# A change to a kernel

A Trainium2 kernel in raw Bass for eight cores. Each change is traced through the code before it is run; then its result is given, and at the end why.

## The inputs

From the reference program:

~~~python
kernel_name = 'mk_seq_postln_d1_jaxref_1024_f8151c'
def setup_inputs(seed: int = 0):
    np.random.seed(seed)
    _w = jnp.asarray
    def _L0_attn_setup():
        import jax, jax.numpy as jnp
        import numpy as np
        B, T = (4, 2048)
        D_MODEL = 1024
        N_HEADS = 8
        HEAD_DIM = 256
        KV_LRANK = 64
        def _orthogonalize_per_head(w):
            chunks = w.reshape(N_HEADS, HEAD_DIM, D_MODEL)
            def ns(m):
                A = m @ m.T
                Bm = 1.5 * jnp.eye(HEAD_DIM, dtype=m.dtype) - 0.5 * A
                return Bm @ m
            return jax.vmap(ns)(chunks).reshape(w.shape)
        key = jax.random.key(seed)
        ks = jax.random.split(key, 6)
        def lin(k, out_dim, in_dim):
            bound = 1.0 / np.sqrt(in_dim)
            return jax.random.uniform(k, (out_dim, in_dim), jnp.float32, -bound, bound)
        Wq = _orthogonalize_per_head(lin(ks[0], N_HEADS * HEAD_DIM, D_MODEL))
        return {'x': jax.random.normal(ks[1], (B, T, D_MODEL), jnp.float32), 'Wq': Wq, 'Wkv_down': lin(ks[2], KV_LRANK, D_MODEL), 'Wk_up': lin(ks[3], N_HEADS * HEAD_DIM, KV_LRANK), 'Wv_up': lin(ks[4], N_HEADS * HEAD_DIM, KV_LRANK), 'Wo': lin(ks[5], D_MODEL, N_HEADS * HEAD_DIM)}
    _L0_attn_in = _L0_attn_setup()
    def _L0_ffn_setup():
        import jax, jax.numpy as jnp
        import numpy as np
        LORA_DIM = 16
        LORA_TOKEN_INDEX = 1
        B, S, D, H = (4, 2048, 1024, 4096)
        key = jax.random.key(seed)
        ks = jax.random.split(key, 6)
        x = jax.random.normal(ks[0], (B, S, D), dtype=jnp.float32)
        W1 = jax.random.normal(ks[1], (H, D), dtype=jnp.float32) * 0.02
        b1 = jnp.zeros((H,), dtype=jnp.float32)
        W2 = jax.random.normal(ks[2], (D, H), dtype=jnp.float32) * 0.02
        b2 = jnp.zeros((D,), dtype=jnp.float32)
        scale = jnp.asarray(0.001, dtype=jnp.float32)
        return {'x': x, 'W1': W1, 'b1': b1, 'W2': W2, 'b2': b2, 'scale': scale}
    _L0_ffn_in = _L0_ffn_setup()
    _d = {
        "L0_attn_x": _L0_attn_in["x"],
        "L0_attn_Wq": _L0_attn_in["Wq"],
        "L0_attn_Wkv_down": _L0_attn_in["Wkv_down"],
        "L0_attn_Wk_up": _L0_attn_in["Wk_up"],
        "L0_attn_Wv_up": _L0_attn_in["Wv_up"],
        "L0_attn_Wo": _L0_attn_in["Wo"],
        "L0_ffn_W1": _L0_ffn_in["W1"],
        "L0_ffn_b1": _L0_ffn_in["b1"],
        "L0_ffn_W2": _L0_ffn_in["W2"],
        "L0_ffn_b2": _L0_ffn_in["b2"],
        "L0_ffn_scale": _L0_ffn_in["scale"],
    }
    _x0 = _d["L0_attn_x"]
    _d["L0_attn_x"] = jax.random.normal(jax.random.fold_in(jax.random.key(seed), 1), (8, 2048, 1024), dtype=_x0.dtype)
    del _x0
    return _d
~~~

## The kernel

This version passes the check below. Parts that the changes do not touch are left out, as marked.

~~~python
import numpy as np
import concourse.bass as bass
import concourse.mybir as mybir
from concourse.bass_utils import run_bass_kernel_spmd
F32 = mybir.dt.float32
F32R = mybir.dt.float32r
BF16 = mybir.dt.bfloat16
AF = mybir.ActivationFunctionType
ALU = mybir.AluOpType
AX = mybir.AxisListType
D, T, H, LR, FF = 1024, 2048, 8, 64, 4096
DC = D // 128
QBS = 512
NQB = T // QBS
KC = T // 128
HCN = FF // 128
LN_EPS = 1e-5
U_CLAMP = 80.0
AL = 64.0
NU = 256
NM = 2 * HCN
NT = 32
HS = 5
def ge(e, sem, v):
    if v > 0:
        e.wait_ge(sem, v)
def u_on_act(n):
    return n % 8 in (0, 2, 3, 5, 6)
N_ACT_U = [sum(u_on_act(i) for i in range(n + 1)) for n in range(NU)]
N_DVE_U = [sum(not u_on_act(i) for i in range(n + 1)) for n in range(NU)]
ZB0 = [(0, 0), (0, 1), (0, 2), (0, 3), (1, 0), (1, 1), (1, 2), (1, 3), (2, 0), (2, 1), (3, 0), (3, 1),
       (2, 2), (2, 3), (3, 2), (3, 3)]
ZB1 = [(tq, cp) for tq in range(4) for cp in range(4)]
def build_nc():
    nc = bass.Bass("TRN2", target_bir_lowering=False, detect_race_conditions=False)
    def din(name, shape):
        return nc.dram_tensor(name, shape, F32, kind="ExternalInput").ap()
    xT = din("xT", [NQB, 128, DC, QBS])
    xtok = din("xtok", [T, D])
    wq = din("wq", [4, 128, 4, D])
    wku = din("wku", [128, 16, 128])
    wvu = din("wvu", [128, 16, 128])
    wkv = din("wkv", [128, DC, LR])
    wo = din("wo", [4, 128, 4, D])
    w1 = din("w1", [HCN, 128, DC, 128])
    w2 = din("w2", [8, 2, 128, 4, 512])
    b1c = din("b1c", [128, HCN])
    b2r = din("b2r", [1, D])
    scl = din("scl", [1, 1])
    out = nc.dram_tensor("out", [T, D], F32, kind="ExternalOutput").ap()
    z1d = nc.dram_tensor("z1d", [T, D], F32, kind="Internal").ap()
    evd = nc.dram_tensor("evd", [4, 4, 256], F32, kind="Internal").ap()
    base = 16640
    def at(name, shape, dt, off):
        return nc.alloc_sbuf_tensor_at(name, shape, dt, offset=base + off)
    idn = at("idn", [128, 128], F32, 0)
    b1s = at("b1s", [128, HCN], F32, 512)
    oddc = at("oddc", [128, DC, 8], F32, 640)
    z1cols = at("z1cols", [128, DC, 16], F32, 896)
    e1b = at("e1b", [128, 2, 128], F32, 1408)
    masks = at("masks", [128, 2, 128], BF16, 1408)
    bst = at("bst", [128, 8, 2, 6], F32, 2432)
    mv = at("mv", [128, 8, 2], F32, 2816)
    rsd = at("rsd", [128, 8], F32, 2880)
# ... lines 65 to 70 left out
    QS = at("QS", [128, NQB, H, QBS], F32R, 3584)
    WQ = at("WQ", [128, 2, 4, D], F32, 3584)
    AT = at("AT", [128, 4, D], F32, 36352)
    WKU = at("WKU", [128, 16, 128], F32, 52736)
    ZM = at("ZM", [128, 2, DC, 2, 512], F32R, 3584)
    KST = at("KST", [128, T], F32R, 69120)
    KVT = at("KVT", [128, KC, 2, 192], F32R, 77312)
    AM = at("AM", [128, 2, DC, 512], F32R, 101888)
    XM = at("XM", [128, 12, 2, 512], F32R, 134656)
    XR = at("XR", [128, 4, 2, 512], F32, 183808)
    KVS = at("KVS", [64, 2, 512], F32, 200192)
    WKV = at("WKV", [128, DC, LR], F32, 204288)
    WKM = at("WKM", [128, 2, DC, LR], F32R, 206336)
    SQK = at("SQK", [128, 2, 512], BF16, 200192)
    SQ = at("SQ", [128, 2, 512], BF16, 210432)
    KTD = at("KTD", [128, 512], F32, 134656)
    ET = at("ET", [128, 4, 1024], F32, 101888)
    EV = at("EV", [128, 4, 1024], F32R, 101888)
    EU = at("EU", [128, 3, 1024], F32R, 118272)
    DT = at("DT", [128, 512], F32, 130560)
    U32 = at("U32", [128, 512], F32, 132608)
    UM = at("UM", [128, 4, 2, 512], F32R, 134656)
    BT = at("BT", [128, 4, 2, D], F32R, 151040)
    XT = at("XT", [128, 4, D], F32, 183808)
    WO = at("WO", [128, 4, D], F32, 183808)
    ZS0 = at("ZS0", [128, 4, D], F32, 183808)
    WVU = at("WVU", [128, 16, 128], F32, 200192)
    HM = at("HM", [128, HS, 2, 1024], F32R, 69120)
    ZS1 = at("ZS1", [128, 2, D], F32, 69120 + 2 * 8192)
    W1R = [at("W1R0", [128, DC, 128], F32, 200192), at("W1R1", [128, DC, 128], F32, 110080)]
    W1M = [at("W1M0", [128, 2, DC, 128], F32R, 204288), at("W1M1", [128, 2, DC, 128], F32R, 114176)]
    W2R = at("W2R", [128, 4, 512], F32, 122368)
    E2 = at("E2", [128, 2, 512], F32, 130560)
    W2M = [at("W2M0", [128, 4, 2, 512], F32R, 134656), at("W2M1", [128, 4, 2, 512], F32R, 183808)]
    ACC = at("ACC", [128, 8, D], F32, 151040)
    S = [nc.alloc_psum_tensor("S0", [128, 1024], F32), nc.alloc_psum_tensor("S1", [128, 1024], F32)]
    P4 = [nc.alloc_psum_tensor(f"P{i}", [128, 512], F32) for i in range(4)]
    PU = P4[0:3]
    PY = P4[3]
    def sem(name):
        return nc.alloc_semaphore(name)
    s_c0, s_c1, s_wvu, s_wo, s_xt = sem("s_c0"), sem("s_c1"), sem("s_wvu"), sem("s_wo"), sem("s_xt")
    s_wq = [sem(f"s_wq{i}") for i in range(2)]
    s_x = [sem(f"s_x{i}") for i in range(4)]
    s_zst, s_evd = sem("s_zst"), sem("s_evd")
    s_out = [sem(f"s_out_{i}") for i in range(8)]
    s_zs0 = [sem(f"s_zs0_{i}") for i in range(2)]
    s_zs1 = sem("s_zs1")
    s_w1 = [sem(f"s_w1_{i}") for i in range(2)]
    s_w2 = [sem(f"s_w2_{i}") for i in range(4)]
    s_e2 = [sem(f"s_e2_{i}") for i in range(2)]
    s_acc = sem("s_acc")
    s_b2 = [sem(f"s_b2_{i}") for i in range(8)]
    pe_at, pe_tr, pe_kv, pe_kn, pe_kt, pe_q, pe_qn = (sem("pe_at"), sem("pe_tr"), sem("pe_kv"), sem("pe_kn"),
                                                     sem("pe_kt"), sem("pe_q"), sem("pe_qn"))
    pe_S, pe_pv, pe_bt, pe_y, pe_z1, pe_zb = (sem("pe_S"), sem("pe_pv"), sem("pe_bt"), sem("pe_y"),
                                             sem("pe_z1"), sem("pe_zb"))
    pe_F, pe_t = sem("pe_F"), sem("pe_t")
    a_at, a_au, a_xa, a_kst, a_kvs, a_sqk, a_qa, a_sqq = (sem("a_at"), sem("a_au"), sem("a_xa"), sem("a_kst"),
                                                        sem("a_kvs"), sem("a_sqk"), sem("a_qa"), sem("a_sqq"))
    a_wk, a_kt = sem("a_wk"), sem("a_kt")
    a_exp, a_eu, a_den, a_ua, a_btu, a_rs = (sem("a_exp"), sem("a_eu"), sem("a_den"), sem("a_ua"), sem("a_btu"),
                                            sem("a_rs"))
    a_za, a_gelu, a_ha, a_w1u, a_w2u, a_r2 = (sem("a_za"), sem("a_gelu"), sem("a_ha"), sem("a_w1u"), sem("a_w2u"),
                                             sem("a_r2"))
    v_wk, v_av, v_xq, v_kst, v_km, v_qq, v_qm, v_kt, v_nb = (sem("v_wk"), sem("v_av"), sem("v_xq"), sem("v_kst"),
                                                          sem("v_km"), sem("v_qq"), sem("v_qm"), sem("v_kt"),
                                                          sem("v_nb"))
    v_eu, v_ev, v_rc, v_u32, v_uq, v_btv, v_r1, v_st, v_z, v_zc = (
        sem("v_eu"), sem("v_ev"), sem("v_rc"), sem("v_u32"), sem("v_uq"), sem("v_btv"), sem("v_r1"), sem("v_st"),
        sem("v_z"), sem("v_zc"))
    v_zq, v_w1f, v_w1v, v_w2f, v_w2v, v_hq, v_add, v_s2, v_n2 = (
        sem("v_zq"), sem("v_w1f"), sem("v_w1v"), sem("v_w2f"), sem("v_w2v"), sem("v_hq"), sem("v_add"),
        sem("v_s2"), sem("v_n2"))
    g_c, g_idn = sem("g_c"), sem("g_idn")
    def f(ap):
        return ap.bitcast(F32)
    def xslot(tb, c):
        return (tb * DC + c) % 12
    def z_out(tq, cp, m):
        h, r = tq // 2, (tq % 2) * 256
        return ZM[:, h, 2 * cp:2 * cp + 2, m, r:r + 256]
    def pv_head(n):
        return n // 8
    def hd(i):
        return PU[i % 3]
    def sync_program(e):
        e.dma_start(out=WKU[:], in_=wku).then_inc(s_c0, 16)
        e.dma_start(out=WKV[:], in_=wkv).then_inc(s_c0, 16)
        def load_wq(p):
            for j in range(4):
                e.dma_start(out=WQ[:, p % 2, j, :], in_=wq[p, :, j, :]).then_inc(s_wq[p % 2], 16)
        def load_x(k):
            tb, j = divmod(k, 4)
            ge(e, v_xq, 2 * (k - 4) + 2)
            e.dma_start(out=XR[:, k % 4, :, :], in_=xT[tb, :, 2 * j:2 * j + 2, :]).then_inc(s_x[k % 4], 16)
        load_wq(0)
        load_wq(1)
        e.dma_start(out=b1s[:], in_=b1c).then_inc(s_c1, 16)
        e.dma_start(out=sclc[:], in_=bass.AP(tensor=scl.tensor, offset=scl.offset,
                                             ap=[[0, 128], [1, 1]])).then_inc(s_c1, 16)
        e.wait_ge(pe_at, 1)
        load_wq(2)
        for k in range(4):
            load_x(k)
        e.wait_ge(pe_at, 2)
        load_wq(3)
        for k in range(4, 16):
            load_x(k)
        e.wait_ge(pe_q, 16)
        e.wait_ge(pe_kt, 4)
        e.dma_start(out=WVU[:], in_=wvu).then_inc(s_wvu, 16)
        for p in range(4):
            if p == 0:
                e.wait_ge(v_xq, 32)
            else:
                e.wait_ge(pe_bt, 2 * p)
            for j in range(4):
                e.dma_start(out=WO[:, j, :], in_=wo[p, :, j, :]).then_inc(s_wo, 16)
        def load_xt(qi):
            for t in range(4):
                r = (qi * 4 + t) * 128
                e.dma_start(out=XT[:, t, :], in_=xtok[r:r + 128, :]).then_inc(s_xt, 16)
        e.wait_ge(pe_bt, 8)
        load_xt(0)
        e.wait_ge(s_zst, 64)
        e.wait_ge(pe_z1, 1)
        load_xt(1)
        def load_w1(m):
            hc = m % HCN
            s = m % 2
            if m == 0:
                e.wait_ge(pe_bt, 8)
                e.wait_ge(s_zst, 64)
            elif m == 1:
                e.wait_ge(pe_pv, 255)
            else:
                e.wait_ge(v_w1v, m - 1)
            e.dma_start(out=W1R[s][:], in_=w1[hc]).then_inc(s_w1[s], 16)
            tok = 1 + 2 * (hc // 8)
            src = z1d[tok:tok + 1, (hc % 8) * 128:(hc % 8 + 1) * 128]
            e.dma_start(out=e1b[:, s, :], in_=bass.AP(tensor=src.tensor, offset=src.offset,
                                                      ap=[[0, 128], [1, 128]])).then_inc(s_w1[s], 16)
        def load_w2(tau):
            g, half = divmod(tau % 16, 2)
            for k in range(4):
                if tau == 0:
                    if k == 0:
                        e.wait_ge(pe_pv, NU)
                else:
                    e.wait_ge(v_w2v, 4 * (tau - 1) + k + 1)
                e.dma_start(out=W2R[:, k, :], in_=w2[g, half, :, k, :]).then_inc(s_w2[k], 16)
        def load_e2(tau):
            g, half = divmod(tau % 16, 2)
            if tau < 2:
                e.wait_ge(v_uq, 16)
            else:
                e.wait_ge(v_w2f, 8 * (tau - 1))
            if tau == 0:
                e.wait_ge(s_evd, 256)
            for ii in range(2):
                src = evd[2 * half + ii, g // 2, :]
                e.dma_start(out=E2[:, tau % 2, ii * 256:(ii + 1) * 256],
                            in_=bass.AP(tensor=src.tensor, offset=src.offset,
                                        ap=[[0, 128], [1, 256]])).then_inc(s_e2[tau % 2], 16)
        load_w1(0)
        e.wait_ge(s_zst, 128)
        load_xt(2)
        e.wait_ge(s_zst, 192)
        for t in range(8):
            if t >= 4:
                e.wait_ge(pe_zb, 4 * (t // 2 - 1))
            e.dma_start(out=ZS0[:, t % 4, :], in_=z1d[t * 128:(t + 1) * 128, :]).then_inc(s_zs0[(t // 2) % 2], 16)
        load_w1(1)
        load_w2(0)
        e.wait_ge(pe_zb, 16)
        load_xt(3)
        load_e2(0)
        load_e2(1)
        load_w1(2)
        load_w1(3)
        load_w2(1)
        load_w1(4)
        load_w1(5)
        load_e2(2)
        load_w2(2)
        load_w1(6)
        for G in range(15):
            load_w1(4 * G + 7)
            if G < 14 and G != 7:
                load_w1(4 * G + 8)
            load_e2(2 * G + 3)
            load_w2(2 * G + 3)
            if G == 7:
                load_w1(4 * G + 8)
            if G < 14:
                load_e2(2 * G + 4)
                load_w2(2 * G + 4)
                load_w1(4 * G + 9)
                load_w1(4 * G + 10)
        for t in range(8):
            e.wait_ge(s_out[t], 32)
        e.nop()
    def tensor_program(e):
        def at_pair(p):
            e.wait_ge(s_wq[p % 2], 64 * (p // 2 + 1))
            if p == 0:
                e.wait_ge(s_c0, 32)
            ge(e, a_at, p - 1)
            for half in range(2):
                for j in range(4):
                    mm = e.matmul(S[p % 2][:, half * 512:(half + 1) * 512], WKU[:, 4 * p + j, :],
                                  WQ[:, p % 2, j, half * 512:(half + 1) * 512], start=(j == 0), stop=(j == 3))
            mm.then_inc(pe_at)
        def tr_pair(p):
            e.wait_ge(a_at, p + 1)
            if p == 0:
                e.wait_ge(g_idn, 2)
            for half in range(2):
                b = 2 * p + half
                ge(e, v_av, b - 1)
                for j in range(4):
                    c = 4 * half + j
                    mm = e.transpose(PU[b % 2][:, j * 128:(j + 1) * 128], AT[:, p, c * 128:(c + 1) * 128], idn[:])
                mm.then_inc(pe_tr)
# ... lines 296 to 334 left out
        def qn(n):
            e.wait_ge(a_sqq, n + 1)
            ge(e, v_qm, n)
            e.matmul(S[0][:, 0:512], masks[:, 0, :], SQ[:, n % 2, :], start=True, stop=True)
            e.matmul(S[0][:, 512:1024], masks[:, 1, :], SQ[:, n % 2, :], start=True, stop=True).then_inc(pe_qn)
# ... lines 340 to 357 left out
        def scores(n):
            qi, h, kk = n // 64, (n // 8) % 8, n % 8
            if n == 0:
                e.wait_ge(v_qm, 16)
                e.wait_ge(v_kst, 4)
                e.wait_ge(a_kst, 4)
                e.wait_ge(v_qq, 32)
            if n == 1:
                e.wait_ge(v_kt, 4)
                e.wait_ge(a_kt, 2)
            ge(e, a_exp, n - 1)
            for j in range(2):
                k0 = (2 * kk + j) * 128
                mm = e.matmul(S[n % 2][:, j * 512:(j + 1) * 512], KST[:, k0:k0 + 128], QS[:, qi, h, :],
                              start=True, stop=True)
            mm.then_inc(pe_S)
        def weighted(n):
            hi, kk = pv_head(n), n % 8
            o = 64 if hi % 2 == 0 else 0
            e.wait_ge(v_ev, n + 1)
            if u_on_act(n):
                e.wait_ge(a_eu, N_ACT_U[n])
            if n == 0:
                e.wait_ge(g_c, 6)
                e.wait_ge(v_kt, 4)
                e.wait_ge(a_kt, 2)
            if kk == 0 and hi >= 3:
                e.wait_ge(v_u32, 2 * ((hi - 3) // 2 + 1))
            for j in range(2):
                kc = 2 * kk + j
                e.matmul(hd(hi)[:], KVT[:, kc, 0, o:o + 128], EU[:, n % 3, j * 512:(j + 1) * 512],
                         start=(kc == 0), stop=False)
                mm = e.matmul(hd(hi)[:], KVT[:, kc, 1, o:o + 128], EV[:, n % 4, j * 512:(j + 1) * 512],
                              start=False, stop=(kc == KC - 1))
            mm.then_inc(pe_pv)
        def bt_half(p, half):
            i = 2 * p + half
            e.wait_ge(s_wo, 64 * (p + 1))
            if i == 0:
                e.wait_ge(s_wvu, 16)
            ge(e, v_btv, i)
            for j in range(4):
                mm = e.matmul(PY[:], WVU[:, 4 * p + j, :], WO[:, j, half * 512:(half + 1) * 512],
                              start=(j == 0), stop=(j == 3))
            mm.then_inc(pe_bt)
        def y_half(qi, j):
            t, half = divmod(j, 2)
            i = 8 * qi + j
            if j == 0:
                e.wait_ge(a_ua, 4 * (qi + 1))
                e.wait_ge(v_uq, 4 * (qi + 1))
                if qi == 0:
                    e.wait_ge(v_btv, 8)
                if qi == 2:
                    e.wait_ge(v_zc, 1)
                if qi == 3:
                    e.wait_ge(v_zq, 16)
            ge(e, v_r1, i)
            for p in range(4):
                e.matmul(PY[:], UM[:, p, 0, t * 128:(t + 1) * 128], BT[:, p, 0, half * 512:(half + 1) * 512],
                         start=(p == 0), stop=False)
                mm = e.matmul(PY[:], UM[:, p, 1, t * 128:(t + 1) * 128], BT[:, p, 1, half * 512:(half + 1) * 512],
                              start=False, stop=(p == 3))
            mm.then_inc(pe_y)
        def z1_cols():
            e.wait_ge(v_z, 1)
            e.wait_ge(v_r1, 8)
            for c in range(DC):
                mm = e.transpose(PY[:, c * 32:(c + 1) * 32], XT[0:32, 0, c * 128:(c + 1) * 128], idn[0:32, 0:32])
            mm.then_inc(pe_z1)
        def zb(b, j):
            i = 16 * b + j
            if b == 0:
                tq, cp = ZB0[j]
                bank = PY[:]
                if j == 0:
                    e.wait_ge(v_r1, 24)
                ge(e, v_zq, i)
                ge(e, a_za, i)
                if cp == 0:
                    e.wait_ge(s_zs0[tq % 2], 32 * (tq // 2 + 1))
                src = [ZS0[:, (2 * tq) % 4, :], ZS0[:, (2 * tq + 1) % 4, :]]
            else:
                tq, cp = ZB1[j]
                bank = S[(j // 2) % 2][:, (j % 2) * 512:(j % 2 + 1) * 512]
                if j < 4:
                    e.wait_ge(v_hq, HCN)
                    e.wait_ge(a_ha, HCN)
                else:
                    e.wait_ge(v_zq, i - 3)
                if cp == 0:
                    e.wait_ge(s_zs1, 32 * (tq + 1))
                src = [ZS1[:, 0, :], ZS1[:, 1, :]]
            for cc in range(2):
                for tt in range(2):
                    c = 2 * cp + cc
                    o = cc * 256 + tt * 128
                    mm = e.transpose(bank[:, o:o + 128], src[tt][:, c * 128:(c + 1) * 128], idn[:])
            mm.then_inc(pe_zb)
        def ffn1(m):
            b = m // HCN
            if m % HCN == 0:
                e.wait_ge(v_zq, 16 * (b + 1))
            e.wait_ge(v_w1v, m + 1)
            e.wait_ge(a_w1u, m + 1)
            if m >= 2:
                e.wait_ge(v_hq, m - 1)
                e.wait_ge(a_ha, m - 1)
            ps = S[m % 2]
            for c in range(DC):
                for k in range(2):
                    for half in range(2):
                        mm = e.matmul(ps[:, half * 512:(half + 1) * 512], W1M[m % 2][:, k, c, :],
                                      ZM[:, half, c, k, :], start=(c == 0 and k == 0),
                                      stop=(c == DC - 1 and k == 1))
            mm.then_inc(pe_F)
        def ffn2(tau, t):
            i = 8 * tau + t
            G = tau // 2
# ... lines 477 to 481 left out
            if i < 4:
                e.wait_ge(v_r1, 32)
                e.wait_ge(v_u32, 32)
            else:
                e.wait_ge(v_add, i - 3)
            ps = P4[i % 4]
            for k in range(4):
                hs = (4 * G + k) % HS
                e.matmul(ps[:], HM[:, hs, 0, t * 128:(t + 1) * 128], W2M[tau % 2][:, k, 0, :],
                         start=(k == 0), stop=False)
                mm = e.matmul(ps[:], HM[:, hs, 1, t * 128:(t + 1) * 128], W2M[tau % 2][:, k, 1, :],
                              start=False, stop=(k == 3))
            mm.then_inc(pe_t)
        scores(0)
        scores(1)
        for n in range(NU + 1):
            qi, u = divmod(n, 64)
            if n + 2 < NU:
                scores(n + 2)
            if n >= 1:
                weighted(n - 1)
            if qi == 0 and u >= 10 and (u - 10) % 12 in (0, 2) and u < 50:
                bt_half((u - 10) // 12, ((u - 10) % 12) // 2)
            if 1 <= qi <= 3 and 8 <= u <= 22 and u % 2 == 0:
                y_half(qi - 1, (u - 8) // 2)
            if qi == 1 and u == 32:
                z1_cols()
            if qi == 3 and 36 <= u <= 58 and u % 2 == 0:
                zb(0, (u - 36) // 2)
        for j in range(12, 16):
            zb(0, j)
        ffn1(0)
        ffn1(1)
        for j in range(8):
            y_half(3, j)
        ffn1(2)
        ffn1(3)
        for G in range(16):
            if G not in (7, 15):
                ffn1(4 * G + 4)
            for t in range(8):
                ffn2(2 * G, t)
                if G == 7 and t in (0, 1, 4, 5):
                    j = 4 * (t // 4) + 2 * (t % 4)
                    zb(1, j)
                    zb(1, j + 1)
            for t in range(8):
                ffn2(2 * G + 1, t)
                if G == 7 and t in (0, 1, 4, 5):
                    j = 8 + 4 * (t // 4) + 2 * (t % 4)
                    zb(1, j)
                    zb(1, j + 1)
            if G == 7:
                ffn1(32)
# ... lines 536 to 539 left out
    def vector_program(e):
        def stt_q(o, a, x):
            return e.scalar_tensor_tensor(o, f(a), -(AL - 1.0), x, op0=ALU.mult, op1=ALU.add)
        def stt_v(o, w, u):
            return e.scalar_tensor_tensor(o, w, AL, f(u), op0=ALU.mult, op1=ALU.subtract)
        def av(b):
            p, half = divmod(b, 2)
            e.wait_ge(a_au, b + 1)
            cs = slice(4 * half, 4 * half + 4)
            pc = slice(p * 128, (p + 1) * 128)
            stt_v(AM[:, 1, cs, pc], PU[b % 2][:].rearrange("p (a b) -> p a b", a=4),
                  AM[:, 0, cs, pc]).then_inc(v_av)
        def xq(tb, c):
            i = tb * DC + c
            e.wait_ge(a_xa, i + 1)
            s = xslot(tb, c)
            stt_q(XM[:, s, 1, :], XM[:, s, 0, :], XR[:, (i // 2) % 4, i % 2, :]).then_inc(v_xq)
        def kst_v(tb):
            e.wait_ge(a_sqk, tb + 1)
            ts = slice(tb * 512, (tb + 1) * 512)
            stt_v(KST[64:128, ts], PY[0:64, :], KST[0:64, ts]).then_inc(v_kst)
        def km(tb):
            e.wait_ge(pe_kn, tb + 1)
            e.reduce_max(kmx[:, tb:tb + 1], PU[2][:], axis=AX.X).then_inc(v_km)
        def kt(i):
# ... lines 565 to 570 left out
            ge(e, v_kt, 2 * i)
            e.tensor_sub(td, src, f(ka)).then_inc(v_kt)
            e.wait_ge(v_kt, 2 * i + 1)
            e.scalar_tensor_tensor(KVT[:, 8 * i:8 * i + 8, 1, 64:128], td, AL - 1.0, src,
                                   op0=ALU.mult, op1=ALU.add).then_inc(v_kt)
        def q_evac(n):
            tb, p = divmod(n, 4)
            e.wait_ge(a_sqq, n + 1)
            stt_q(QS[64:128, tb, 2 * p, :], QS[0:64, tb, 2 * p, :], PU[n % 2][0:64, :]).then_inc(v_qq)
            stt_q(QS[64:128, tb, 2 * p + 1, :], QS[0:64, tb, 2 * p + 1, :], PU[n % 2][64:128, :]).then_inc(v_qq)
        def qm(n):
            tb, p = divmod(n, 4)
            e.wait_ge(pe_qn, n + 1)
            e.reduce_max(qmx[:, 8 * tb + 2 * p:8 * tb + 2 * p + 2],
                         S[0][:].rearrange("p (a b) -> p a b", a=2), axis=AX.X).then_inc(v_qm)
# ... lines 586 to 594 left out
        for tb in range(NQB):
            kst_v(tb)
            for p in range(4):
                n = 4 * tb + p
                q_evac(n)
                if tb < 3 and p in (1, 3):
                    for c in range(4 if p == 3 else 0, 8 if p == 3 else 4):
                        xq(tb + 1, c)
                if p == 0:
# ... lines 604 to 614 left out
        e.wait_ge(v_nb, 2)
        e.tensor_scalar(nbias[:], nbias[:], U_CLAMP, -1.0, op0=ALU.min, op1=ALU.mult).then_inc(v_nb)
        def unit(n):
            x = ET[:, n % 4, :]
            if not u_on_act(n):
                e.wait_ge(a_exp, n + 1)
                ge(e, pe_pv, n - 2)
                e.tensor_scalar_mul(EU[:, n % 3, :], x, (AL - 1.0) / AL).then_inc(v_eu)
                e.wait_ge(v_eu, N_DVE_U[n])
            else:
                e.wait_ge(a_eu, N_ACT_U[n])
            e.tensor_sub(EV[:, n % 4, :], x, f(EU[:, n % 3, :])).then_inc(v_ev)
        def recip(P, k):
            if k == 0:
                e.wait_ge(a_den, 2 * P + 2)
            cs = slice(k * 128, (k + 1) * 128)
            e.reciprocal(DT[:, cs], DT[:, cs]).then_inc(v_rc)
        def u32(P):
            e.wait_ge(v_rc, 4 * P + 4)
            ge(e, a_ua, P)
            ge(e, v_uq, P)
            for h in range(2):
                ps = slice(h * 64, h * 64 + 64)
                e.tensor_mul(U32[ps, :], hd(2 * P + h)[ps, :], DT[ps, :]).then_inc(v_u32)
        def uq(P):
            e.wait_ge(a_ua, P + 1)
            stt_q(UM[:, P % 4, 1, :], UM[:, P % 4, 0, :], U32[:]).then_inc(v_uq)
        def epilogue(P, k):
            if 2 <= k <= 5:
                recip(P, k - 2)
            if k == 5:
                u32(P)
            if k == (8 if P % 4 == 0 else 6):
                uq(P)
        def btv(i):
            p, half = divmod(i, 2)
            e.wait_ge(a_btu, i + 1)
            hs = slice(half * 512, (half + 1) * 512)
            stt_v(BT[:, p, 1, hs], PY[:], BT[:, p, 0, hs]).then_inc(v_btv)
        def r1(qi, j):
            t, half = divmod(j, 2)
            i = 8 * qi + j
            hs = slice(half * 512, (half + 1) * 512)
            e.wait_ge(pe_y, i + 1)
            e.wait_ge(s_xt, 64 * (qi + 1))
            e.tensor_add(XT[:, t, hs], PY[:], XT[:, t, hs]).then_inc(v_r1)
            e.wait_ge(v_r1, i + 1)
            e.bn_stats(bst[:, t, half, :], XT[:, t, hs]).then_inc(v_st)
            if half == 1:
                e.wait_ge(v_st, 13 * qi + 3 * t + 2)
                e.bn_aggr(mv[:, t, :], bst[:, t, :, :]).then_inc(v_st)
        def var_eps(qi):
            e.wait_ge(v_st, 13 * qi + 12)
            e.tensor_scalar_add(rsd[:, 0:4], mv[:, 0:4, 1], LN_EPS).then_inc(v_st)
        def z_norm(qi, t):
            e.wait_ge(a_rs, 2 * (qi + 1))
            e.tensor_scalar(XT[:, t, :], XT[:, t, :], mv[:, t, 0:1], lnv[:, t:t + 1],
                            op0=ALU.subtract, op1=ALU.mult).then_inc(v_z)
        def z_cols():
            e.wait_ge(pe_z1, 1)
            e.wait_ge(s_c1, 32)
            e.tensor_scalar(oddc[:], PY[:, 0:256].rearrange("p (c t) -> p c t", c=8)[:, :, 2:18:2],
                            sclc[:], None, op0=ALU.mult).then_inc(v_zc)
        def zq(i):
            b, j = divmod(i, 16)
            tq, cp = (ZB0 if b == 0 else ZB1)[j]
            bank = PY[:] if b == 0 else S[(j // 2) % 2][:, (j % 2) * 512:(j % 2 + 1) * 512]
            e.wait_ge(a_za, i + 1)
            stt_q(z_out(tq, cp, 1), z_out(tq, cp, 0), bank.rearrange("p (a b) -> p a b", a=2)).then_inc(v_zq)
        def w1_fold(m):
            hc, s = m % HCN, m % 2
            e.wait_ge(s_w1[s], 32 * (m // 2 + 1))
            if m == 0:
                e.wait_ge(v_zc, 1)
            for c in range(DC):
                fold = e.scalar_tensor_tensor(W1R[s][:, c, :], e1b[:, s, :],
                                              oddc[:, c, hc // 8:hc // 8 + 1], W1R[s][:, c, :],
                                              op0=ALU.mult, op1=ALU.add)
            fold.then_inc(v_w1f)
        def w1_v(m):
            s = m % 2
            e.wait_ge(a_w1u, m + 1)
            stt_v(W1M[s][:, 1, :, :], W1R[s][:], W1M[s][:, 0, :, :]).then_inc(v_w1v)
        def w2_fold(tau, k):
# ... lines 699 to 703 left out
            for ii in range(2):
                cs = slice(ii * 256, (ii + 1) * 256)
                j = 4 + 2 * half + ii
                e.scalar_tensor_tensor(W2R[:, k, cs], E2[:, tau % 2, cs], oddc[:, hc % 8, j:j + 1],
                                       W2R[:, k, cs], op0=ALU.mult, op1=ALU.add).then_inc(v_w2f)
        def w2_v(tau, k):
            e.wait_ge(a_w2u, 4 * tau + k + 1)
            stt_v(W2M[tau % 2][:, k, 1, :], W2R[:, k, :], W2M[tau % 2][:, k, 0, :]).then_inc(v_w2v)
        def w2_prep(tau):
            w2_fold(tau, 0)
            w2_fold(tau, 1)
            w2_v(tau, 0)
            w2_fold(tau, 2)
            w2_v(tau, 1)
            w2_fold(tau, 3)
            w2_v(tau, 2)
            w2_v(tau, 3)
        def hq(m):
            s = m % HS
            e.wait_ge(a_ha, m + 1)
            stt_q(HM[:, s, 1, :], HM[:, s, 0, :], S[m % 2][:]).then_inc(v_hq)
        def add(tau, t):
            i = 8 * tau + t
            b, half = tau // 16, tau % 2
            hs = slice(half * 512, (half + 1) * 512)
            e.wait_ge(pe_t, i + 1)
            if tau % 16 < 2 and half == 0:
                e.wait_ge(s_b2[t], 16 * (b + 1))
            e.tensor_add(ACC[:, t, hs], P4[i % 4][:], ACC[:, t, hs]).then_inc(v_add)
        def stats2(b, t):
            e.wait_ge(v_add, 8 * (16 * b + 15) + t + 1)
            for half in range(2):
                e.bn_stats(bst[:, t, half, :], ACC[:, t, half * 512:(half + 1) * 512]).then_inc(v_s2)
            e.wait_ge(v_s2, 32 * b + 4 * t + 2)
            e.bn_aggr(mv[:, t, :], bst[:, t, :, :]).then_inc(v_s2)
            e.wait_ge(v_s2, 32 * b + 4 * t + 3)
            e.tensor_scalar_add(rsd[:, t:t + 1], mv[:, t, 1:2], LN_EPS).then_inc(v_s2)
        def norm2(b, t):
            e.wait_ge(a_r2, 2 if b == 0 else 2 + 2 * (t + 1))
            e.tensor_scalar(ACC[:, t, :], ACC[:, t, :], mv[:, t, 0:1], lnv[:, t:t + 1],
                            op0=ALU.subtract, op1=ALU.mult).then_inc(v_n2)
        e.wait_ge(v_nb, 3)
        for n in range(NU):
            qi, u = divmod(n, 64)
            unit(n)
            if n >= 16:
                epilogue(n // 16 - 1, n % 16)
            if qi == 0 and u >= 11 and (u - 11) % 12 in (0, 2) and u < 51:
                btv(2 * ((u - 11) // 12) + ((u - 11) % 12) // 2)
            if qi >= 1 and 9 <= u <= 23 and u % 2 == 1:
                r1(qi - 1, (u - 9) // 2)
            if qi >= 1 and u == 24:
                var_eps(qi - 1)
            if qi >= 1 and 27 <= u <= 30:
                z_norm(qi - 1, u - 27)
            if qi == 1 and u == 33:
                z_cols()
            if qi == 3 and u == 31:
                w1_fold(0)
            if qi == 3 and u == 33:
                w1_v(0)
            if qi == 3 and 37 <= u <= 59 and u % 2 == 1:
                zq((u - 37) // 2)
        for i in range(12, 16):
            zq(i)
        for k in range(2, 6):
            epilogue(15, k)
        w1_fold(1)
        epilogue(15, 6)
        w1_v(1)
        hq(0)
        w1_fold(2)
        for j in range(2):
            r1(3, j)
        w1_v(2)
        for j in range(2, 5):
            r1(3, j)
        hq(1)
        w1_fold(3)
        for j in range(5, 8):
            r1(3, j)
        w1_v(3)
        var_eps(3)
        w2_prep(0)
        for t in range(4):
            z_norm(3, t)
        hq(2)
        w1_fold(4)
# ... lines 792 to 867 left out
    def scalar_program(e):
        def scaled(o, x, s):
            return e.activation(out=o, in_=x, func=AF.Copy, scale=s)
        def at_copy(p):
            e.wait_ge(pe_at, p + 1)
            scaled(AT[:, p, :], S[p % 2][:], 1.0 / 16.0).then_inc(a_at)
        def au(b):
            p, half = divmod(b, 2)
            e.wait_ge(pe_tr, b + 1)
            scaled(AM[:, 0, 4 * half:4 * half + 4, p * 128:(p + 1) * 128],
                   PU[b % 2][:].rearrange("p (a b) -> p a b", a=4), AL - 1.0).then_inc(a_au)
        def xa(tb, c):
            i = tb * DC + c
            k = i // 2
            if i % 2 == 0:
                e.wait_ge(s_x[k % 4], 16 * (k // 4 + 1))
            if i >= 12:
                ptb = (i - 12) // DC
                e.wait_ge(pe_q, 4 * (ptb + 1))
            scaled(XM[:, xslot(tb, c), 0, :], XR[:, k % 4, i % 2, :], 1.0 / AL).then_inc(a_xa)
        def kv_evac(tb):
            e.wait_ge(pe_kv, tb + 1)
            scaled(KST[0:64, tb * 512:(tb + 1) * 512], PY[0:64, :], AL - 1.0).then_inc(a_kst)
            ge(e, pe_kt, tb - 1)
            scaled(KVS[:, tb % 2, :], PY[0:64, :], 1.0).then_inc(a_kvs)
            ge(e, pe_kn, tb - 1)
            e.activation(out=SQK[64:128, tb % 2, :], in_=PY[0:64, :], func=AF.Square).then_inc(a_sqk)
        def q_evac(n):
            tb, p = divmod(n, 4)
            e.wait_ge(pe_q, n + 1)
            if n == 0:
                e.wait_ge(pe_tr, 8)
            scaled(QS[0:64, tb, 2 * p, :], PU[n % 2][0:64, :], 1.0 / AL).then_inc(a_qa)
            scaled(QS[0:64, tb, 2 * p + 1, :], PU[n % 2][64:128, :], 1.0 / AL).then_inc(a_qa)
            ge(e, pe_qn, n - 1)
            e.activation(out=SQ[:, n % 2, :], in_=PU[n % 2][:], func=AF.Square).then_inc(a_sqq)
        def kt_a(i):
            e.wait_ge(pe_kt, 2 * i + 2)
            if i == 0:
                e.wait_ge(g_c, 6)
            scaled(KVT[:, 8 * i:8 * i + 8, 0, 64:128],
                   S[1][:, i * 512:(i + 1) * 512].rearrange("p (a b) -> p a b", a=8), 1.0).then_inc(a_kt)
        e.wait_ge(s_c0, 32)
        scaled(WKM[:, 0, :, :], WKV[:], AL - 1.0).then_inc(a_wk)
        at_copy(0)
        at_copy(1)
# ... lines 914 to 923 left out
        for tb in range(NQB):
            kv_evac(tb)
            for p in range(4):
                q_evac(4 * tb + p)
                if tb < 3 and p in (1, 3):
                    for c in range(4 if p == 3 else 0, 8 if p == 3 else 4):
                        xa(tb + 1, c)
        kt_a(0)
        kt_a(1)
        def exp(n):
            qi, h = n // 64, (n // 8) % 8
            e.wait_ge(pe_S, n + 1)
            ge(e, pe_pv, n - 3)
            if n == 0:
                e.wait_ge(v_nb, 3)
            e.activation(out=ET[:, n % 4, :], in_=S[n % 2][:], func=AF.Exp,
                         bias=nbias[:, 8 * qi + h:8 * qi + h + 1], scale=1.0).then_inc(a_exp)
        def eu(n):
            e.wait_ge(a_exp, n + 1)
            ge(e, pe_pv, n - 2)
            scaled(EU[:, n % 3, :], ET[:, n % 4, :], (AL - 1.0) / AL).then_inc(a_eu)
        def den(P, h):
            ge(e, v_u32, 2 * P)
            e.wait_ge(pe_pv, 16 * P + 8 * (h + 1))
            src = hd(2 * P + h)[64:128, :] if h == 0 else hd(2 * P + h)[0:64, :]
            scaled(DT[h * 64:h * 64 + 64, :], src, 1.0).then_inc(a_den)
        def ua(P):
            e.wait_ge(v_u32, 2 * P + 2)
            ge(e, pe_y, 8 * (P // 4))
            scaled(UM[:, P % 4, 0, :], U32[:], 1.0 / AL).then_inc(a_ua)
        def btu(i):
            p, half = divmod(i, 2)
            e.wait_ge(pe_bt, i + 1)
            scaled(BT[:, p, 0, half * 512:(half + 1) * 512], PY[:], AL - 1.0).then_inc(a_btu)
        def rstd(qi):
            e.wait_ge(v_st, 13 * qi + 13)
            e.activation(out=rsd[:, 4:8], in_=rsd[:, 0:4], func=AF.Ln).then_inc(a_rs)
            e.wait_ge(a_rs, 2 * qi + 1)
            ge(e, v_z, 4 * qi)
            e.activation(out=lnv[:, 0:4], in_=rsd[:, 4:8], func=AF.Exp, scale=-0.5).then_inc(a_rs)
        def za(i):
            b, j = divmod(i, 16)
            tq, cp = (ZB0 if b == 0 else ZB1)[j]
            bank = PY[:] if b == 0 else S[(j // 2) % 2][:, (j % 2) * 512:(j % 2 + 1) * 512]
            e.wait_ge(pe_zb, i + 1)
            if i == 0:
                e.wait_ge(pe_S, 192)
            if i == 12:
                e.wait_ge(pe_S, NU)
            if i == 16:
                e.wait_ge(pe_F, HCN)
            scaled(z_out(tq, cp, 0), bank.rearrange("p (a b) -> p a b", a=2), 1.0 / AL).then_inc(a_za)
        def gelu_h(m):
            b, hc, s = m // HCN, m % HCN, m % HS
            ps = S[m % 2]
            e.wait_ge(pe_F, m + 1)
            e.activation(out=ps[:], in_=ps[:], func=AF.Gelu, bias=b1s[:, hc:hc + 1]).then_inc(a_gelu)
            e.wait_ge(a_gelu, m + 1)
            if m >= HS:
                e.wait_ge(pe_t, 16 * ((m - HS) // 4 + 1))
            if m == 32:
                e.wait_ge(pe_zb, 32)
            scaled(HM[:, s, 0, :], ps[:], 1.0 / AL).then_inc(a_ha)
        def w1_u(m):
            s = m % 2
            e.wait_ge(v_w1f, m + 1)
            if m == 1:
                e.wait_ge(pe_pv, NU)
            ge(e, pe_F, m - 1)
            scaled(W1M[s][:, 0, :, :], W1R[s][:], AL - 1.0).then_inc(a_w1u)
        def w2_u(tau, k):
            e.wait_ge(v_w2f, 8 * tau + 2 * k + 2)
            if tau == 0:
                e.wait_ge(pe_y, 32)
            elif tau == 1:
                e.wait_ge(s_zst, 256)
            else:
                e.wait_ge(pe_t, 8 * (tau - 1))
            scaled(W2M[tau % 2][:, k, 0, :], W2R[:, k, :], AL - 1.0).then_inc(a_w2u)
        exp(0)
        for n in range(NU):
            qi, u = divmod(n, 64)
            if n + 1 < NU:
                exp(n + 1)
            if u_on_act(n):
                eu(n)
            P, k = n // 16, n % 16
            if k == 10:
                den(P, 0)
            if P >= 1 and k == 1:
                den(P - 1, 1)
            if P >= 1 and k == (8 if (P - 1) % 4 == 0 else 6):
                ua(P - 1)
            if qi == 0 and u >= 11 and (u - 11) % 12 in (0, 2) and u < 51:
                btu(2 * ((u - 11) // 12) + ((u - 11) % 12) // 2)
            if qi >= 1 and u == 25:
                rstd(qi - 1)
            if qi == 3 and u == 32:
                w1_u(0)
            if qi == 3 and 37 <= u <= 59 and u % 2 == 1:
                za((u - 37) // 2)
        for i in range(12, 16):
            za(i)
        den(15, 1)
        w1_u(1)
        ua(15)
        gelu_h(0)
        w1_u(2)
        gelu_h(1)
        w1_u(3)
        rstd(3)
        for k in range(4):
            w2_u(0, k)
# ... lines 1037 to 1085 left out
    def gpsimd_program(e):
# ... lines 1087 to 1103 left out
        for qi in range(NQB):
            for t in range(4):
                e.wait_ge(v_z, 4 * qi + t + 1)
                r = (qi * 4 + t) * 128
                e.dma_start(out=z1d[r:r + 128, :], in_=XT[:, t, :]).then_inc(s_zst, 16)
            if qi == 0:
                e.wait_ge(s_zst, 64)
                for i in range(4):
                    for r in range(4):
# ... lines 1113 to 1126 left out
        def store_out(b):
            for t in range(8):
                e.wait_ge(v_n2, 8 * b + t + 1)
                r = (8 * b + t) * 128
                e.dma_start(out=out[r:r + 128, :], in_=ACC[:, t, :]).then_inc(s_out[t], 16)
# ... lines 1132 to 1151 left out
_NC_CACHE = None
def kernel(L0_attn_x, L0_attn_Wq, L0_attn_Wkv_down, L0_attn_Wk_up, L0_attn_Wv_up,
           L0_attn_Wo, L0_ffn_W1, L0_ffn_b1, L0_ffn_W2, L0_ffn_b2, L0_ffn_scale):
    global _NC_CACHE
    def arr(a):
        return np.asarray(a, dtype=np.float32)
    def padded(wu):
        o = np.zeros((128, 16, 128), np.float32)
        w = arr(wu).reshape(16, 128, LR)
        for fc in range(16):
            k = ((fc // 2) % 2) * 64
            o[:, fc, k:k + 64] = w[fc]
        return o
    x = arr(L0_attn_x)
    B = x.shape[0]
# ... lines 1167 to 1178 left out
    if _NC_CACHE is None:
        _NC_CACHE = build_nc()
# ... lines 1181 to 1188 left out
~~~

## The check

Each version is built for the chip and then run in the instruction-level simulator with its race detector on. The run must end, and the outputs must be finite and agree with the reference within bounds. A version can fail by a data race, a semaphore race, a deadlock, NaN or inf, wrong values, a read of memory that it has not written, or a refusal by the build. The simulator fills memory that was never written with NaN and refuses most reads of bytes that still belong to an earlier tile.

## Change 1, to the kernel above

~~~diff
--- before.py
+++ after.py
@@ -24,8 +24,11 @@
 def ge(e, sem, v):
     if v > 0:
         e.wait_ge(sem, v)
+BT_U = {10: 0, 12: 1, 22: 2, 24: 3, 36: 4, 38: 5, 50: 6, 52: 7}
 def u_on_act(n):
-    return n % 8 in (0, 2, 3, 5, 6)
+    if n >= 64 and 10 <= n % 64 < 36:
+        return n % 4 != 3
+    return n % 2 == 0
 N_ACT_U = [sum(u_on_act(i) for i in range(n + 1)) for n in range(NU)]
 N_DVE_U = [sum(not u_on_act(i) for i in range(n + 1)) for n in range(NU)]
 ZB0 = [(0, 0), (0, 1), (0, 2), (0, 3), (1, 0), (1, 1), (1, 2), (1, 3), (2, 0), (2, 1), (3, 0), (3, 1),
@@ -49,6 +52,8 @@
     scl = din("scl", [1, 1])
     out = nc.dram_tensor("out", [T, D], F32, kind="ExternalOutput").ap()
     z1d = nc.dram_tensor("z1d", [T, D], F32, kind="Internal").ap()
+    dnd = nc.dram_tensor("dnd", [2, 2, 512], F32, kind="Internal").ap()
+    rcd = nc.dram_tensor("rcd", [2, 2, 512], F32, kind="Internal").ap()
     evd = nc.dram_tensor("evd", [4, 4, 256], F32, kind="Internal").ap()
     base = 16640
     def at(name, shape, dt, off):
@@ -95,6 +100,8 @@
     WO = at("WO", [128, 4, D], F32, 183808)
     ZS0 = at("ZS0", [128, 4, D], F32, 183808)
     WVU = at("WVU", [128, 16, 128], F32, 200192)
+    DN = at("DN", [128, 512], F32, 208384)
+    RC = at("RC", [128, 8], F32, 210432)
     HM = at("HM", [128, HS, 2, 1024], F32R, 69120)
     ZS1 = at("ZS1", [128, 2, D], F32, 69120 + 2 * 8192)
     W1R = [at("W1R0", [128, DC, 128], F32, 200192), at("W1R1", [128, DC, 128], F32, 110080)]
@@ -120,6 +127,7 @@
     s_w2 = [sem(f"s_w2_{i}") for i in range(4)]
     s_e2 = [sem(f"s_e2_{i}") for i in range(2)]
     s_acc = sem("s_acc")
+    s_dn, s_di, s_ro, s_ri = sem("s_dn"), sem("s_di"), sem("s_ro"), sem("s_ri")
     s_b2 = [sem(f"s_b2_{i}") for i in range(8)]
     pe_at, pe_tr, pe_kv, pe_kn, pe_kt, pe_q, pe_qn = (sem("pe_at"), sem("pe_tr"), sem("pe_kv"), sem("pe_kn"),
                                                      sem("pe_kt"), sem("pe_q"), sem("pe_qn"))
@@ -180,22 +188,41 @@
         e.wait_ge(pe_q, 16)
         e.wait_ge(pe_kt, 4)
         e.dma_start(out=WVU[:], in_=wvu).then_inc(s_wvu, 16)
-        for p in range(4):
+        def load_wo(p):
             if p == 0:
                 e.wait_ge(v_xq, 32)
             else:
                 e.wait_ge(pe_bt, 2 * p)
             for j in range(4):
                 e.dma_start(out=WO[:, j, :], in_=wo[p, :, j, :]).then_inc(s_wo, 16)
+        def den_in(P):
+            for h in range(2):
+                e.wait_ge(a_den, 2 * P + h + 1)
+                r = 64 if h == 0 else 0
+                e.dma_start(out=dnd[P % 2, h:h + 1, :], in_=DN[r:r + 1, :]).then_inc(s_dn, 16)
+            e.wait_ge(s_dn, 32 * (P + 1))
+            src = dnd[P % 2, 0:1, 0:1]
+            e.dma_start(out=RC[:], in_=bass.AP(tensor=src.tensor, offset=src.offset,
+                                               ap=[[8, 128], [1, 8]])).then_inc(s_di, 16)
+        def den_out(P):
+            e.wait_ge(v_rc, P + 1)
+            dst = rcd[P % 2, 0:1, 0:1]
+            e.dma_start(out=bass.AP(tensor=dst.tensor, offset=dst.offset, ap=[[8, 128], [1, 8]]),
+                        in_=RC[:]).then_inc(s_ro, 16)
+            e.wait_ge(s_ro, 16 * (P + 1))
+            ge(e, v_u32, 2 * P)
+            for h in range(2):
+                src = rcd[P % 2, h:h + 1, :]
+                e.dma_start(out=DT[h * 64:h * 64 + 64, :],
+                            in_=bass.AP(tensor=src.tensor, offset=src.offset,
+                                        ap=[[0, 64], [1, 512]])).then_inc(s_ri, 16)
+        def den_trip(P):
+            den_in(P)
+            den_out(P)
         def load_xt(qi):
             for t in range(4):
                 r = (qi * 4 + t) * 128
                 e.dma_start(out=XT[:, t, :], in_=xtok[r:r + 128, :]).then_inc(s_xt, 16)
-        e.wait_ge(pe_bt, 8)
-        load_xt(0)
-        e.wait_ge(s_zst, 64)
-        e.wait_ge(pe_z1, 1)
-        load_xt(1)
         def load_w1(m):
             hc = m % HCN
             s = m % 2
@@ -233,16 +260,41 @@
                 e.dma_start(out=E2[:, tau % 2, ii * 256:(ii + 1) * 256],
                             in_=bass.AP(tensor=src.tensor, offset=src.offset,
                                         ap=[[0, 128], [1, 256]])).then_inc(s_e2[tau % 2], 16)
-        load_w1(0)
-        e.wait_ge(s_zst, 128)
-        load_xt(2)
-        e.wait_ge(s_zst, 192)
-        for t in range(8):
+        def load_zs0(t):
             if t >= 4:
                 e.wait_ge(pe_zb, 4 * (t // 2 - 1))
             e.dma_start(out=ZS0[:, t % 4, :], in_=z1d[t * 128:(t + 1) * 128, :]).then_inc(s_zs0[(t // 2) % 2], 16)
+        load_wo(0)
+        load_wo(1)
+        den_trip(0)
+        load_wo(2)
+        den_trip(1)
+        load_wo(3)
+        den_trip(2)
+        e.wait_ge(pe_bt, 8)
+        load_xt(0)
+        for P in range(3, 6):
+            den_trip(P)
+        e.wait_ge(s_zst, 64)
+        e.wait_ge(pe_z1, 1)
+        load_xt(1)
+        load_w1(0)
+        for P in range(6, 10):
+            den_trip(P)
+        e.wait_ge(s_zst, 128)
+        load_xt(2)
+        for P in range(10, 14):
+            den_trip(P)
+        e.wait_ge(s_zst, 192)
+        for t in range(6):
+            load_zs0(t)
+        den_trip(14)
+        load_zs0(6)
+        load_zs0(7)
         load_w1(1)
+        den_in(15)
         load_w2(0)
+        den_out(15)
         e.wait_ge(pe_zb, 16)
         load_xt(3)
         load_e2(0)
@@ -382,7 +434,7 @@
                 e.wait_ge(v_kt, 4)
                 e.wait_ge(a_kt, 2)
             if kk == 0 and hi >= 3:
-                e.wait_ge(v_u32, 2 * ((hi - 3) // 2 + 1))
+                e.wait_ge(v_u32, hi - 2)
             for j in range(2):
                 kc = 2 * kk + j
                 e.matmul(hd(hi)[:], KVT[:, kc, 0, o:o + 128], EU[:, n % 3, j * 512:(j + 1) * 512],
@@ -500,14 +552,14 @@
                 scores(n + 2)
             if n >= 1:
                 weighted(n - 1)
-            if qi == 0 and u >= 10 and (u - 10) % 12 in (0, 2) and u < 50:
-                bt_half((u - 10) // 12, ((u - 10) % 12) // 2)
-            if 1 <= qi <= 3 and 8 <= u <= 22 and u % 2 == 0:
-                y_half(qi - 1, (u - 8) // 2)
-            if qi == 1 and u == 32:
+            if qi == 0 and u in BT_U:
+                bt_half(BT_U[u] // 2, BT_U[u] % 2)
+            if 1 <= qi <= 3 and 12 <= u <= 26 and u % 2 == 0:
+                y_half(qi - 1, (u - 12) // 2)
+            if qi == 1 and u == 36:
                 z1_cols()
-            if qi == 3 and 36 <= u <= 58 and u % 2 == 0:
-                zb(0, (u - 36) // 2)
+            if qi == 3 and 40 <= u <= 62 and u % 2 == 0:
+                zb(0, (u - 40) // 2)
         for j in range(12, 16):
             zb(0, j)
         ffn1(0)
@@ -624,27 +676,27 @@
             else:
                 e.wait_ge(a_eu, N_ACT_U[n])
             e.tensor_sub(EV[:, n % 4, :], x, f(EU[:, n % 3, :])).then_inc(v_ev)
-        def recip(P, k):
-            if k == 0:
-                e.wait_ge(a_den, 2 * P + 2)
-            cs = slice(k * 128, (k + 1) * 128)
-            e.reciprocal(DT[:, cs], DT[:, cs]).then_inc(v_rc)
-        def u32(P):
-            e.wait_ge(v_rc, 4 * P + 4)
-            ge(e, a_ua, P)
-            ge(e, v_uq, P)
-            for h in range(2):
-                ps = slice(h * 64, h * 64 + 64)
-                e.tensor_mul(U32[ps, :], hd(2 * P + h)[ps, :], DT[ps, :]).then_inc(v_u32)
+        def recip(P):
+            e.wait_ge(s_di, 16 * (P + 1))
+            e.reciprocal(RC[:], RC[:]).then_inc(v_rc)
+        def u32(P, h):
+            if h == 0:
+                e.wait_ge(s_ri, 32 * (P + 1))
+                ge(e, a_ua, P)
+                ge(e, v_uq, P)
+            ps = slice(h * 64, h * 64 + 64)
+            e.tensor_mul(U32[ps, :], hd(2 * P + h)[ps, :], DT[ps, :]).then_inc(v_u32)
         def uq(P):
             e.wait_ge(a_ua, P + 1)
             stt_q(UM[:, P % 4, 1, :], UM[:, P % 4, 0, :], U32[:]).then_inc(v_uq)
         def epilogue(P, k):
-            if 2 <= k <= 5:
-                recip(P, k - 2)
-            if k == 5:
-                u32(P)
-            if k == (8 if P % 4 == 0 else 6):
+            if k == 4:
+                recip(P)
+            if k == 7:
+                u32(P, 0)
+            if k == 8:
+                u32(P, 1)
+            if k == (13 if P % 4 == 0 else 10):
                 uq(P)
         def btv(i):
             p, half = divmod(i, 2)
@@ -748,28 +800,29 @@
             unit(n)
             if n >= 16:
                 epilogue(n // 16 - 1, n % 16)
-            if qi == 0 and u >= 11 and (u - 11) % 12 in (0, 2) and u < 51:
-                btv(2 * ((u - 11) // 12) + ((u - 11) % 12) // 2)
-            if qi >= 1 and 9 <= u <= 23 and u % 2 == 1:
-                r1(qi - 1, (u - 9) // 2)
-            if qi >= 1 and u == 24:
+            if qi == 0 and u - 1 in BT_U:
+                btv(BT_U[u - 1])
+            if qi >= 1 and 13 <= u <= 27 and u % 2 == 1:
+                r1(qi - 1, (u - 13) // 2)
+            if qi >= 1 and u == 28:
                 var_eps(qi - 1)
-            if qi >= 1 and 27 <= u <= 30:
-                z_norm(qi - 1, u - 27)
-            if qi == 1 and u == 33:
+            if qi >= 1 and 31 <= u <= 34:
+                z_norm(qi - 1, u - 31)
+            if qi == 1 and u == 37:
                 z_cols()
             if qi == 3 and u == 31:
                 w1_fold(0)
             if qi == 3 and u == 33:
                 w1_v(0)
-            if qi == 3 and 37 <= u <= 59 and u % 2 == 1:
-                zq((u - 37) // 2)
+            if qi == 3 and 41 <= u <= 63 and u % 2 == 1:
+                zq((u - 41) // 2)
         for i in range(12, 16):
             zq(i)
-        for k in range(2, 6):
-            epilogue(15, k)
+        recip(15)
         w1_fold(1)
-        epilogue(15, 6)
+        u32(15, 0)
+        u32(15, 1)
+        uq(15)
         w1_v(1)
         hq(0)
         w1_fold(2)
@@ -943,10 +996,11 @@
             ge(e, pe_pv, n - 2)
             scaled(EU[:, n % 3, :], ET[:, n % 4, :], (AL - 1.0) / AL).then_inc(a_eu)
         def den(P, h):
-            ge(e, v_u32, 2 * P)
+            if P >= 1:
+                e.wait_ge(s_dn, 32 * P)
             e.wait_ge(pe_pv, 16 * P + 8 * (h + 1))
-            src = hd(2 * P + h)[64:128, :] if h == 0 else hd(2 * P + h)[0:64, :]
-            scaled(DT[h * 64:h * 64 + 64, :], src, 1.0).then_inc(a_den)
+            r = 64 if h == 0 else 0
+            scaled(DN[r:r + 1, :], hd(2 * P + h)[r:r + 1, :], 1.0).then_inc(a_den)
         def ua(P):
             e.wait_ge(v_u32, 2 * P + 2)
             ge(e, pe_y, 8 * (P // 4))
@@ -1012,16 +1066,16 @@
                 den(P, 0)
             if P >= 1 and k == 1:
                 den(P - 1, 1)
-            if P >= 1 and k == (8 if (P - 1) % 4 == 0 else 6):
+            if P >= 1 and k == (12 if (P - 1) % 4 == 0 else 9):
                 ua(P - 1)
-            if qi == 0 and u >= 11 and (u - 11) % 12 in (0, 2) and u < 51:
-                btu(2 * ((u - 11) // 12) + ((u - 11) % 12) // 2)
-            if qi >= 1 and u == 25:
+            if qi == 0 and u - 1 in BT_U:
+                btu(BT_U[u - 1])
+            if qi >= 1 and u == 29:
                 rstd(qi - 1)
             if qi == 3 and u == 32:
                 w1_u(0)
-            if qi == 3 and 37 <= u <= 59 and u % 2 == 1:
-                za((u - 37) // 2)
+            if qi == 3 and 41 <= u <= 63 and u % 2 == 1:
+                za((u - 41) // 2)
         for i in range(12, 16):
             za(i)
         den(15, 1)
~~~

### Trace

1. The diff, in order.
- `BT_U` and a new `u_on_act(n)`: these decide which engine writes each EU slot, and they move the bt_half/btu/btv steps.
- `dnd`, `rcd`: new DRAM tensors [2,2,512].
- `DN` [128,512] F32 at 208384 and `RC` [128,8] F32 at 210432: new SBUF names. `s_dn, s_di, s_ro, s_ri`: new semaphores.
- Sync: `load_wo`, `den_in`, `den_out`, `load_zs0`; the denominator trips are interleaved with the loads.
- PE: `weighted` waits `v_u32 >= hi - 2`; y_half, z1_cols and zb move four units later.
- DVE: `recip(P)` on RC; `u32(P, h)` split in two; a new epilogue schedule; r1, var_eps, z_norm, z_cols and zq move later. `w1_fold(0)` stays at u=31 and `w1_v(0)` at u=33.
- ACT: `den` writes one row of DN; ua, btu, rstd and za move. `w1_u(0)` stays at u=32.

2. EU split. For an ACT unit, `weighted` waits `a_eu >= N_ACT_U[n]`, recomputed from the new function. For a DVE unit, `unit` waits `v_eu >= N_DVE_U[n]` before v_ev. Both writers hold `ge(e, pe_pv, n - 2)`, so slot n%3 is free of unit n-3. At n=74, u=10, 10%4=2, so ACT writes; at n=75, u=11, 11%4=3, so DVE writes. The counts agree on both sides, and this closes.

3. The DRAM trip. For P=0, den(0,0) writes DN row 64 and den(0,1) writes row 0. Two DMAs copy them to dnd, and `e.wait_ge(s_dn, 32 * (P + 1))` waits for the full 32. The source pattern [[8,128],[1,8]] covers 1024 contiguous floats, exactly dnd[P%2]. The return is `ap=[[0, 64], [1, 512]]` into 64 partitions of DT. Is it legal to reuse one semaphore for two DMAs in flight? The Trainium skill's DMA page warns that intermediate counts do not tell which bytes landed; here the waits for `32 * (P + 1)` take the total of all DMAs issued so far, so it closes.

4. Reuse within the trip. den(P,·) waits `s_dn, 32 * P`, so both earlier reads of DN are done. den_in(P) overwrites RC after den_out(P-1) waited s_ro. DT is refilled after `v_u32 >= 2P`. rcd[P%2] is rewritten after v_rc P+1; DVE issues recip(P) after u32(P-1,0) waited `s_ri, 32 * P`, so the reads of P-2 are done. dnd is covered likewise, since v_rc follows s_di. Closed among its own users.

5. PU banks. hd(3) is PU[0], which held head 0. `weighted(24)` waits v_u32 >= 1, the increment of u32(0,0). hd(4) is PU[1] and waits 2, the increment of u32(0,1). Both den reads precede, because u32(P,0) waits s_ri, which follows a_den. Closed.

6. Can sync stall the others? First: den_trip(0) needs ACT n=17 and DVE n=20; load_wo(2) follows and serves bt_half at PE n=36. Middle: den_trip(5) needs n=97 and DVE n=100, then load_xt(1) waits pe_z1 at PE n=100; that data is needed at n=141. y_half(0) at PE n=76 needs ua(3) at ACT 73 and uq(3) at DVE 74. ua(4) at ACT 92 needs pe_y 8, from PE 90. Late: den_trip(13) needs den(13,1) at ACT n=225 and recip at DVE 228; load_zs0(4) waits pe_zb 4, from PE n=238; den_trip(14) needs ACT 241 and DVE 244; load_zs0(6), (7) feed zb j=10 at PE 252. Last: den_in(15) follows den(15,1), whose za(12..15) need zb, zq and `pe_S` at NU; den_out(15) needs recip(15). No cycle is found in the printed lines.

7. Bytes of DN and RC. DN runs 208384 to 210432; RC runs 210432 to 210464. Neighbours: WVU ends at 200192+8192=208384, which is clear. WKM is 206336 to 210432 and SQ is 210432 to 212480. Both are last read by PE before the first weighted unit, and den(0,0) waits `pe_pv` 8, so PE has passed them; RC's DMA waits a_den after that. Closed for these two.

8. The other tenant: `W1M0` [128,2,DC,128] at 204288. Its size is 2*8*128*4 = 8192 bytes, so it ends at 212480. Plane k=0 is 204288 to 208384; plane k=1 is 208384 to 212480. Plane 1 therefore contains all of DN and RC, on every partition. Is plane 1 written while DN and RC are still in use? `w1_v(0)` runs on DVE at qi=3, u=33, that is n=225, and writes `W1M[s][:, 1, :, :]`. The trips run to P=15, past n=256. The lifetimes overlap.

9. Ordering at n=225. w1_v(0) waits only `a_w1u >= 1`, from w1_u(0) at ACT n=224.
- den(13,0) ran at ACT n=218, so its write of DN row 64 is ordered before w1_v(0). The DMA that reads this row, in den_in(13), is waited for by nothing on DVE before n=228 (`s_di, 16 * 14`). So w1_v(0)'s write and that read are unordered.
- den(13,1) runs at ACT n=225, after w1_u(0), and writes DN[0:1]. It waits s_dn 416 and pe_pv 224. The latter reaches back to weighted(223) and v_ev 224, DVE unit 223, before w1_v(0). No wait on v_w1v precedes it on ACT. Two engines write the same bytes with no order either way.
- den_in(13)'s DMA into RC waits a_den 28 and s_dn, and writes 210432 to 210464, also unordered with w1_v(0).

10. Does anything earlier order trip 12 against w1_v(0)? u32(12,0) at DVE n=215 waits s_ri 416, which follows s_ro and s_dn for P=12. Trip 12 is clean, so P=13 is the first collision.

11. Consequence for values. Trips 14 and 15 also overwrite plane 1 of W1M0 before or during `ffn1(0)`, which reads `W1M[m % 2][:, k, c, :]` after waiting v_w1v and a_w1u but no trip semaphore. In return, w1_v(0) may overwrite a denominator that is still to be read. Wrong values would follow, but the unordered accesses come first and hold on every schedule.

12. Remaining places. The ACT single-row copy from PSUM partition 64 or 0 to the same SBUF partition breaks no stated rule. E2 over DT and U32 still waits v_uq 16. The lines left out (gpsimd_program, ffn2, w2_fold and others) do not bear on W1M0 against DN.

13. Weighing: the trip's counts and the queue order hold. The aliasing of DN and RC with W1M0's second plane is a fault on every schedule, met near unit 225 as accesses by DVE, ACT and DMA that nothing orders. The corrupted values rank behind it. The forecast is a data race.

Verdict before the run: it fails with a data race (chance of passing: 3 in 100).

### Result

The version failed with a data race.

~~~text
RaceCondition: Single-core race (core 0)
WRITE(W1M0_91) without proper synchronization with prior op READ(DN_85) that updates s_dn to 432, but this WRITE only waited on s_dn >= 416. The prior op is SDMA packets on HWDGE queue of SP (qSPDynamicHW) engines 0 (#145 on engine 0).
Prior Instruction I-350 :  SP DMACopy out=[dt.float32@dnd_set+1024:[[512, 1], [1, 512]]] in=[dt.float32@DN_85_set+32768:[[512, 1], [1, 512]]] queue=qSPDynamicHW mode=Copy oob_is_err=True cce_op=AluOpType.bypass single_packet=False ant_dge_precooked=True  update:S[s_dn]+=16
Current Instruction I-10318 : DVE TensorScalarPtr out=[dt.float32r@W1M0_91_set+1024:[[2048, 128], [1, 1024]]] in=[dt.float32@W1R0_89_set:[[1024, 128], [1, 1024]], 64, dt.float32@W1M0_91_set:[[2048, 128], [1, 1024]]] op0=AluOpType.mult reverse0=False op1=AluOpType.subtract reverse1=False apply_transpose=False is_tensor_scalar_addr=False is_scalar_tensor_tensor=True is_tensor_tensor_scan=False negate_second_output=False  update:S[v_w1v]++1
~~~

## Trying a fix

Step 9 found it: I-10318 is `w1_v(0)`, whose plane 1 covers DN. I-350 is `den_in(13)` reading row 64 (element 32768), raising `s_dn` to 432; `u32(12, 0)` had covered only 416. The repair must place that write after trip 15; full attention-time SBUF favours this over relocation.

~~~diff
--- before.py
+++ after.py
@@ -813,6 +813,4 @@
             if qi == 3 and u == 31:
                 w1_fold(0)
-            if qi == 3 and u == 33:
-                w1_v(0)
             if qi == 3 and 41 <= u <= 63 and u % 2 == 1:
                 zq((u - 41) // 2)
@@ -823,4 +821,5 @@
         u32(15, 0)
         u32(15, 1)
+        w1_v(0)
         uq(15)
         w1_v(1)
~~~

`u32(15, 0)` waits `s_ri` 512, issued only after `s_dn` 512 and `s_ro` 256, so every DN and RC access precedes the moved write. The new risk is a cycle: `ffn1(0)` now waits for trip 15. That trip needs `za(15)` and `recip(15)`, both fed by work before `ffn1(0)`, and sync waits on `v_w1v` only after `den_out(15)`. `v_w1v` keeps its order. A hidden late fault remains possible, but passing looks likely. Chance of passing: 87 in 100.

The patched version passed the check.

The pass confirms that moving `w1_v(0)` behind `u32(15, 1)` orders it after all uses of DN and RC, with no cycle through `ffn1(0)`; the patched version was not run on a chip. This cures the fault. It gives up preparing plane 1 during attention. "full attention-time SBUF" was a guess, since lines 65 to 70 are left out, and the printed lines speak against it as a reason: with a wait on `v_u32`, `DT` could hold the row, and they leave `bst[:, 4:8]` idle during attention, enough for RC.

## Why change 1 failed

The rule, shown by the message: an engine's write over bytes that an earlier DMA reads must be ordered after that DMA's completion; an earlier trip's completion does not cover a later one. Before the change the denominators stayed in `DT`, outside `W1M0`.

A chip is harmed too (not run): in the failing version `den(14,0)` waits `pe_pv` 232, hence DVE unit 231, so it certainly overwrites weights that `w1_v(0)` wrote before `ffn1(0)` reads them.

The trace in hindsight. The forecast of a data race was right. Steps 8 and 9 decided it, and both hold; the message reports the first unordered pair that step 9 lists. Step 12's remark that the left-out lines "do not bear" rests on unprinted code. Step 6's search for a stall was not settled by the failing run; the patched version keeps the same trip order and passed, though with `w1_v(0)` later. The overwritten weights of step 11 are a real second effect, absent from the patched version, where plane 1 is written after the last trip.

To carry over. When a change adds buffers at fixed offsets, intersect their byte ranges with every tenant, including later-phase ones, over the new buffers' whole lifetime, and find the order between the last access of one tenant, by an engine or a DMA, and the first write of the next.
